# Tail hand-off of the GELU rows (buffer depth, split of the final adds between engines) and start-up phase offsets for the state kernel

A Trainium2 kernel in raw Bass, reviewed for correctness before it was run.

## The reference

~~~python
import numpy as np
import jax
import jax.numpy as jnp
def _softmax(x, axis=-1):
    return jax.nn.softmax(x, axis=axis)
def _gelu(x):
    return jax.nn.gelu(x, approximate=True)
def _silu(x):
    return jax.nn.silu(x)
def _sigmoid(x):
    return jax.nn.sigmoid(x)
def _layernorm(x, axis=-1, eps=1e-05):
    m = jnp.mean(x, axis=axis, keepdims=True)
    v = jnp.var(x, axis=axis, keepdims=True)
    return (x - m) / jnp.sqrt(v + eps)
def _scatter_add(tgt, idx, src, axis=0):
    return tgt.at[idx].add(src)
def _segment_sum(src, seg, n):
    return jax.ops.segment_sum(src, seg, n)
kernel_name = 'mk_adaln_ffn_d2_seqx_r8_3f1e5d'
def setup_inputs(seed: int=0):
    np.random.seed(seed)
    _w = jnp.asarray
    def _rec_inputs():
        import jax
        import jax.numpy as jnp
        _rk = jax.random.key(seed)
        x = -0.0003929 + 0.9999 * jax.random.normal(jax.random.fold_in(_rk, 1), (64, 32, 512), jnp.float32)
        _lenS = 32 - jax.random.randint(jax.random.fold_in(_rk, 7), (64,), 0, max(1, 32 // 4) + 1, jnp.int32)
        _lenS2 = 32 - jax.random.randint(jax.random.fold_in(_rk, 8), (64,), 0, max(1, 32 // 4) + 1, jnp.int32)
        itok_B_78_3631 = jax.random.randint(jax.random.fold_in(_rk, 11), (64,), 78, 454, jnp.int32)
        itok_B_2_6 = jax.random.randint(jax.random.fold_in(_rk, 12), (64,), 2, 7, jnp.int32)
        return (x, itok_B_78_3631, itok_B_2_6)
    x, itok_B_78_3631, itok_B_2_6 = _rec_inputs()
    def _L0_cond_setup():
        import math
        import jax, jax.numpy as jnp
        import numpy as np
        B, H, N, L = (16, 32, 64, 512)
        DT_MIN, DT_MAX = (0.001, 0.1)
        def _get_kernel(log_dt, C, log_A_real, A_imag, length):
            dt = jnp.exp(log_dt)
            Cc = C[..., 0] + 1j * C[..., 1]
            A = -jnp.exp(log_A_real) + 1j * A_imag
            dtA = A * dt[:, None]
            Ct = Cc * (jnp.exp(dtA) - 1.0) / A
            P = dtA[:, :, None] * jnp.arange(length, dtype=jnp.float32)
            K = 2.0 * jnp.einsum('hn,hnl->hl', Ct, jnp.exp(P)).real
            return K
        key = jax.random.key(seed)
        ks = jax.random.split(key, 5)
        u = jax.random.normal(ks[0], (B, H, L), dtype=jnp.float32)
        log_dt = jax.random.uniform(ks[1], (H,), dtype=jnp.float32) * (math.log(DT_MAX) - math.log(DT_MIN)) + math.log(DT_MIN)
        C = jax.random.normal(ks[2], (H, N, 2), dtype=jnp.float32)
        log_A_real = jnp.log(0.5 * jnp.ones((H, N), dtype=jnp.float32))
        A_imag = math.pi * jnp.broadcast_to(jnp.arange(N, dtype=jnp.float32), (H, N))
        D = jax.random.normal(ks[3], (H,), dtype=jnp.float32)
        length = jax.random.randint(ks[4], (B,), 1, L + 1, dtype=jnp.int32)
        return {'u': u, 'log_dt': log_dt, 'C': C, 'log_A_real': log_A_real, 'A_imag': A_imag, 'D': D, 'length': length}
    _L0_cond_all = _L0_cond_setup()
    _L0_cond_in = {k: v for k, v in _L0_cond_all.items() if k in ('log_dt', 'C', 'log_A_real', 'A_imag', 'D')}
    del _L0_cond_all
    def _L0_ffn_setup():
        import jax, jax.numpy as jnp
        import numpy as np
        BS = 128
        FP8_MAX = 448.0
        def act_quant(x):
            T, K = x.shape
            xb = x.reshape(T, K // BS, BS)
            amax = jnp.max(jnp.abs(xb), axis=-1)
            scale = amax / FP8_MAX + 1e-12
            xq = (xb / scale[:, :, None]).reshape(T, K)
            return (xq, scale)
        def linear_dsv3(x, wq, w_scale):
            T, K = x.shape
            N = wq.shape[0]
            xq, xs = act_quant(x)
            xdq = (xq.reshape(T, K // BS, BS) * xs[:, :, None]).reshape(T, K)
            wdq = (wq.reshape(N // BS, BS, K // BS, BS) * w_scale[:, None, :, None]).reshape(N, K)
            return xdq @ wdq.T
        key = jax.random.key(seed)
        ks = jax.random.split(key, 4)
        DIM, INTER = (512, 1792)
        def make_qweight(k, n, m):
            w = jax.random.normal(k, (n, m), dtype=jnp.float32) * 0.02
            wb = w.reshape(n // BS, BS, m // BS, BS)
            amax = jnp.max(jnp.abs(wb), axis=(1, 3))
            scale = amax / FP8_MAX + 1e-12
            wq = (wb / scale[:, None, :, None]).reshape(n, m)
            return (wq, scale)
        x = jax.random.normal(ks[0], (2, 128, DIM), dtype=jnp.float32)
        w1, w1_scale = make_qweight(ks[1], INTER, DIM)
        w3, w3_scale = make_qweight(ks[2], INTER, DIM)
        w2, w2_scale = make_qweight(ks[3], DIM, INTER)
        return {'x': x, 'w1': w1, 'w1_scale': w1_scale, 'w3': w3, 'w3_scale': w3_scale, 'w2': w2, 'w2_scale': w2_scale}
    _L0_ffn_all = _L0_ffn_setup()
    _L0_ffn_in = {k: v for k, v in _L0_ffn_all.items() if k in ('w1', 'w1_scale', 'w3', 'w3_scale', 'w2', 'w2_scale')}
    del _L0_ffn_all
    def _L1_cond_setup():
        import jax, jax.numpy as jnp
        import numpy as np
        B, N, H, F = (4, 64, 512, 1376)
        L, R, RANK = (1, 16, 16)
        SCALE = 0.5
        key = jax.random.key(seed)
        ks = jax.random.split(key, 12)
        nrm = lambda k, shape, fan: jax.random.normal(k, shape, jnp.float32) * fan ** (-0.5)
        inp = {'x': jax.random.normal(ks[0], (B, N, H), jnp.float32), 'W_gate': nrm(ks[1], (F, H), H), 'W_up': nrm(ks[2], (F, H), H), 'W_down': nrm(ks[3], (H, F), F), 'A_gate': nrm(ks[4], (L, R, RANK, H), H), 'B_gate': nrm(ks[5], (L, R, F, RANK), RANK), 'A_up': nrm(ks[6], (L, R, RANK, H), H), 'B_up': nrm(ks[7], (L, R, F, RANK), RANK), 'A_down': nrm(ks[8], (L, R, RANK, F), F), 'B_down': nrm(ks[9], (L, R, H, RANK), RANK), 'lora_indices': jax.random.randint(ks[10], (B,), 0, R), 'layer_idx': 0}
        return inp
    _L1_cond_all = _L1_cond_setup()
    _L1_cond_in = {k: v for k, v in _L1_cond_all.items() if k in ('W_gate', 'W_up', 'W_down', 'A_gate', 'B_gate', 'A_up', 'B_up', 'A_down', 'B_down')}
    del _L1_cond_all
    def _L1_ffn_setup():
        import jax, jax.numpy as jnp
        import numpy as np
        EPS = 1e-05
        def rms_norm(x):
            return x * jax.lax.rsqrt(jnp.mean(x * x, axis=-1, keepdims=True) + EPS)
        def activation_quant(x):
            scale = 127.0 / jnp.clip(jnp.max(jnp.abs(x), axis=-1, keepdims=True), EPS, None)
            return jnp.clip(jnp.round(x * scale), -128.0, 127.0) / scale
        def weight_quant(w):
            scale = 1.0 / jnp.clip(jnp.mean(jnp.abs(w)), EPS, None)
            return jnp.clip(jnp.round(w * scale), -1.0, 1.0) / scale
        key = jax.random.key(seed)
        k1, k2, k3 = jax.random.split(key, 3)
        B, S, D = (4, 256, 512)
        x = jax.random.normal(k1, (B, S, D), dtype=jnp.float32)
        W = jax.random.normal(k2, (D, D), dtype=jnp.float32) * (1.0 / np.sqrt(D))
        b = jax.random.normal(k3, (D,), dtype=jnp.float32) * 0.02
        return {'x': x, 'W': W, 'b': b}
    _L1_ffn_all = _L1_ffn_setup()
    _L1_ffn_in = {k: v for k, v in _L1_ffn_all.items() if k in ('W', 'b')}
    del _L1_ffn_all
    return {'x': x, 'itok_B_78_3631': itok_B_78_3631, 'itok_B_2_6': itok_B_2_6, 'L0_cond_log_dt': _L0_cond_in['log_dt'], 'L0_cond_C': _L0_cond_in['C'], 'L0_cond_log_A_real': _L0_cond_in['log_A_real'], 'L0_cond_A_imag': _L0_cond_in['A_imag'], 'L0_cond_D': _L0_cond_in['D'], 'L0_ffn_w1': _L0_ffn_in['w1'], 'L0_ffn_w1_scale': _L0_ffn_in['w1_scale'], 'L0_ffn_w3': _L0_ffn_in['w3'], 'L0_ffn_w3_scale': _L0_ffn_in['w3_scale'], 'L0_ffn_w2': _L0_ffn_in['w2'], 'L0_ffn_w2_scale': _L0_ffn_in['w2_scale'], 'L1_cond_W_gate': _L1_cond_in['W_gate'], 'L1_cond_W_up': _L1_cond_in['W_up'], 'L1_cond_W_down': _L1_cond_in['W_down'], 'L1_cond_A_gate': _L1_cond_in['A_gate'], 'L1_cond_B_gate': _L1_cond_in['B_gate'], 'L1_cond_A_up': _L1_cond_in['A_up'], 'L1_cond_B_up': _L1_cond_in['B_up'], 'L1_cond_A_down': _L1_cond_in['A_down'], 'L1_cond_B_down': _L1_cond_in['B_down'], 'L1_ffn_W': _L1_ffn_in['W'], 'L1_ffn_b': _L1_ffn_in['b']}
def reference(x, itok_B_78_3631, itok_B_2_6, L0_cond_log_dt, L0_cond_C, L0_cond_log_A_real, L0_cond_A_imag, L0_cond_D, L0_ffn_w1, L0_ffn_w1_scale, L0_ffn_w3, L0_ffn_w3_scale, L0_ffn_w2, L0_ffn_w2_scale, L1_cond_W_gate, L1_cond_W_up, L1_cond_W_down, L1_cond_A_gate, L1_cond_B_gate, L1_cond_A_up, L1_cond_B_up, L1_cond_A_down, L1_cond_B_down, L1_ffn_W, L1_ffn_b):
    import jax
    import jax.numpy as jnp
    def _L0_cond_ref(u, log_dt, C, log_A_real, A_imag, D, length):
        import math
        import jax, jax.numpy as jnp
        import numpy as np
        B, H, N, L = (16, 32, 64, 512)
        DT_MIN, DT_MAX = (0.001, 0.1)
        def _get_kernel(log_dt, C, log_A_real, A_imag, length):
            dt = jnp.exp(log_dt)
            Cc = C[..., 0] + 1j * C[..., 1]
            A = -jnp.exp(log_A_real) + 1j * A_imag
            dtA = A * dt[:, None]
            Ct = Cc * (jnp.exp(dtA) - 1.0) / A
            P = dtA[:, :, None] * jnp.arange(length, dtype=jnp.float32)
            K = 2.0 * jnp.einsum('hn,hnl->hl', Ct, jnp.exp(P)).real
            return K
        Bq, Hq, Lq = u.shape
        K = _get_kernel(log_dt, C, log_A_real, A_imag, Lq)
        n = 2 * Lq
        kf = jnp.fft.rfft(K, n=n)
        uf = jnp.fft.rfft(u, n=n)
        y = jnp.fft.irfft(uf * kf[None], n=n)[..., :Lq]
        y = y + u * D[:, None]
        mask = (jnp.arange(Lq)[None, :] < length[:, None]).astype(u.dtype)
        return y * mask[:, None, :]
    def _L0_ffn_ref(x, w1, w1_scale, w3, w3_scale, w2, w2_scale):
        import jax, jax.numpy as jnp
        import numpy as np
        BS = 128
        FP8_MAX = 448.0
        def act_quant(x):
            T, K = x.shape
            xb = x.reshape(T, K // BS, BS)
            amax = jnp.max(jnp.abs(xb), axis=-1)
            scale = amax / FP8_MAX + 1e-12
            xq = (xb / scale[:, :, None]).reshape(T, K)
            return (xq, scale)
        def linear_dsv3(x, wq, w_scale):
            T, K = x.shape
            N = wq.shape[0]
            xq, xs = act_quant(x)
            xdq = (xq.reshape(T, K // BS, BS) * xs[:, :, None]).reshape(T, K)
            wdq = (wq.reshape(N // BS, BS, K // BS, BS) * w_scale[:, None, :, None]).reshape(N, K)
            return xdq @ wdq.T
        B, S, D = x.shape
        xf = x.reshape(-1, D)
        g = linear_dsv3(xf, w1, w1_scale)
        u = linear_dsv3(xf, w3, w3_scale)
        h = jax.nn.silu(g) * u
        y = linear_dsv3(h, w2, w2_scale)
        return y.reshape(B, S, D)
    def _L1_cond_ref(x, W_gate, W_up, W_down, A_gate, B_gate, A_up, B_up, A_down, B_down, lora_indices, layer_idx):
        import jax, jax.numpy as jnp
        import numpy as np
        B, N, H, F = (4, 64, 512, 1376)
        L, R, RANK = (1, 16, 16)
        SCALE = 0.5
        def lora_add(base, inp, A, B):
            Ab = A[layer_idx][lora_indices]
            Bb = B[layer_idx][lora_indices]
            t = jnp.einsum('bri,bni->bnr', Ab, inp)
            return base + jnp.einsum('bor,bnr->bno', Bb, t) * SCALE
        gate = lora_add(jnp.einsum('bnh,fh->bnf', x, W_gate), x, A_gate, B_gate)
        up = lora_add(jnp.einsum('bnh,fh->bnf', x, W_up), x, A_up, B_up)
        act = jax.nn.silu(gate) * up
        down = lora_add(jnp.einsum('bnf,hf->bnh', act, W_down), act, A_down, B_down)
        return down
    def _L1_ffn_ref(x, W, b):
        import jax, jax.numpy as jnp
        import numpy as np
        EPS = 1e-05
        def rms_norm(x):
            return x * jax.lax.rsqrt(jnp.mean(x * x, axis=-1, keepdims=True) + EPS)
        def activation_quant(x):
            scale = 127.0 / jnp.clip(jnp.max(jnp.abs(x), axis=-1, keepdims=True), EPS, None)
            return jnp.clip(jnp.round(x * scale), -128.0, 127.0) / scale
        def weight_quant(w):
            scale = 1.0 / jnp.clip(jnp.mean(jnp.abs(w)), EPS, None)
            return jnp.clip(jnp.round(w * scale), -1.0, 1.0) / scale
        xn = rms_norm(x)
        xq = xn + jax.lax.stop_gradient(activation_quant(xn) - xn)
        wq = W + jax.lax.stop_gradient(weight_quant(W) - W)
        y = jnp.einsum('bsd,od->bso', xq, wq) + b
        return x + jax.nn.gelu(y, approximate=False)
    x = x + _L0_ffn_ref(_L0_cond_ref(x, L0_cond_log_dt, L0_cond_C, L0_cond_log_A_real, L0_cond_A_imag, L0_cond_D, itok_B_78_3631), L0_ffn_w1, L0_ffn_w1_scale, L0_ffn_w3, L0_ffn_w3_scale, L0_ffn_w2, L0_ffn_w2_scale)
    x = x + _L1_ffn_ref(_L1_cond_ref(x, L1_cond_W_gate, L1_cond_W_up, L1_cond_W_down, L1_cond_A_gate, L1_cond_B_gate, L1_cond_A_up, L1_cond_B_up, L1_cond_A_down, L1_cond_B_down, itok_B_2_6, 0), L1_ffn_W, L1_ffn_b)
    return x
_drawn_inputs = setup_inputs
def setup_inputs(seed=0):
    import zlib
    import numpy as np
    out = dict(_drawn_inputs(seed))
    spreads = {'L0_cond_log_A_real': (-0.6931471824645996, 0.6)}
    factors = {'L0_ffn_w3_scale': 2.916, 'L0_ffn_w2_scale': 3.793, 'L1_ffn_b': 56.248, 'L1_ffn_W': 2.797}
    for name, (base, spread) in spreads.items():
        noise = np.random.default_rng([zlib.crc32(name.encode()), seed]).standard_normal(out[name].shape)
        drawn = base * np.exp(spread * noise) if base else spread * noise
        out[name] = jnp.asarray(drawn.astype(out[name].dtype))
    for name, factor in factors.items():
        out[name] = (out[name] * factor).astype(out[name].dtype)
    return out
~~~

## The kernel before

This version passed the check below.

Parts that the change does not touch are left out, as marked.

~~~python
from contextlib import ExitStack
import numpy as np
import concourse.bass as bass
from concourse import mybir
F32 = mybir.dt.float32
F32R = mybir.dt.float32r
BF16 = mybir.dt.bfloat16
I32 = mybir.dt.int32
ALU = mybir.AluOpType
ACT = mybir.ActivationFunctionType
AX = mybir.AxisListType
P = 128
BATCH, HEADS, L = 64, 32, 512
TOK = BATCH * HEADS
KB = L // P
NT = 4
TT = TOK // NT
HPT = HEADS // NT
BPT = BATCH // NT
F0, F1 = 1792, 1376
NF0 = F0 // P
NF1 = -(-F1 // P)
NC0 = NF0 // 2
NC1 = -(-NF1 // 2)
EXP, RANK = 16, 16
GB = P // RANK
NG = BATCH // GB
NSUB = TOK // P
GT = GB * HEADS
NSTATE = 64
NA, NB = 16, 32
KROW = L + P
YD = 3
MAGIC = float(3 << 22)
LN2_HI, LN2_LO = 0.693359375, -2.12194440e-4
LOG2E = 1.4426950408889634
TWO_PI = 6.283185
EPS = 1e-5
def bc(ap, dim, n):
    ap = ap.unsqueeze(dim)
    shape = list(ap.shape)
    shape[dim] = n
    return ap.to_broadcast(shape)
def build(nc, x_t, par, d_row, length, idx, w0, sc0, w1, tab_a, tab_l, tab_bd, wq, bias, rowbase, out):
    with ExitStack() as top:
        scope = [top]
        def sb(name, shape, dt=F32):
            return scope[0].enter_context(nc.sbuf_tensor(name, shape, dt))
        def sem(name):
            return top.enter_context(nc.semaphore(name))
        krev = nc.dram_tensor("krev", (HEADS, KROW), F32, kind="Internal").ap()
        ps_gu = [top.enter_context(nc.psum_tensor(f"ps_gu{i}", [P, 512], F32))[:] for i in range(3)]
        ps_d = top.enter_context(nc.psum_tensor("ps_d", [P, 4, 512], F32))
        ps_t = top.enter_context(nc.psum_tensor("ps_t", [P, 512], F32))
        G_BANK, U_BANK = (0, 2), (1, 0)
# ... lines 56 to 84 left out
        def by_head(t):
            return t[:].rearrange("p k (b h) -> p k b h", h=HEADS)
        def past(eng, s, n):
            if not (isinstance(n, int) and n == 0):
                eng.wait_ge(s, n)
        def mm3(pe, out_ap, st_hi, st_lo, mv_hi, mv_lo, start, stop, skip=False):
            pe.matmul(out_ap, st_hi, mv_hi, start=start, stop=False, skip_group_check=skip)
# ... lines 92 to 95 left out
        s_x, s_sc0, s_T = sem("s_x"), sem("s_sc0"), sem("s_T")
        s_grid, s_sin, s_theta, s_sf, s_kp, s_ks, s_kz = (sem(n) for n in (
            "s_grid", "s_sin", "s_theta", "s_sf", "s_kp", "s_ks", "s_kz"))
        s_kw = [sem(f"s_kw{i}") for i in range(2)]
        s_step, s_pw, s_mag, s_coef, s_plink, s_T0, s_den = (
# ... lines 101 to 117 left out
        e_w = [sem(f"e_w{i}") for i in range(2)]
        e_zf, e_xs, e_xt, e_y, e_yb, e_gb, e_op, e_od, e_out = (sem(n) for n in (
            "e_zf", "e_xs", "e_xt", "e_y", "e_yb", "e_gb", "e_op", "e_od", "e_out"))
        ss, am, ra, cc, dq = (sb(n, [P, NSUB]) for n in ("ss", "am", "ra", "cc", "dq"))
        with ExitStack() as layer0:
            scope[0] = layer0
            scale0 = sb("scale0", [P, NF0, 12])
            cmask = sb("cmask", [P, KB, BATCH])
            toep = sb("toep", [P, HPT, L])
            ytmp = sb("ytmp", [P, 2, 2, KB * BATCH])
            w_all = sb("w_all", [P, KB * L])
            par_sb = sb("par_sb", [P, 5, HEADS])
            drow = sb("drow", [1, HEADS])
            ixr = sb("ixr", [P, NG], I32)
            rowb = sb("rowb", [P, NG], I32)
            len_i = sb("len_i", [P, BATCH], I32)
            len_f = sb("len_f", [P, BATCH])
            pos = sb("pos", [P, KB, BATCH])
            pow2 = sb("pow2", [P, 9])
            lgrid = sb("lgrid", [P, 64])
            phase = sb("phase", [P, 64])
            dm = sb("dm", [1, HEADS, NB])
            onehot = sb("onehot", [1, NA])
            zero = sb("zero", [HEADS, P])
            k_sb = sb("k_sb", [NA, HEADS, NB])
            e2 = sb("e2", [P, 2, HEADS])
            sm = [sb(f"sm{i}", [P, HEADS]) for i in range(18)]
            pin = sb("pin", [P, 9, HEADS])
            pw = sb("pw", [P, 9, HEADS])
            tmp = [sb(f"tmp{i}", [P, 9 * HEADS]) for i in range(4)]
            kint = sb("kint", [P, 9 * HEADS], I32)
            S = sb("S", [P, HEADS, NA])
            S2 = sb("S2", [P, HEADS, NA])
            Fm = sb("Fm", [P, HEADS, NB])
            trig_small = (sb("sin1", [P, HEADS])[:], sb("sin2", [P, HEADS])[:])
            mag = w_all[:, 0:HEADS * (NA + NB)].rearrange("p (h n) -> p h n", h=HEADS)
            theta = toep[:, 0:4].rearrange("p a n -> p (a n)").rearrange("p (h n) -> p h n", n=64)
            trig = toep[:, 4:8].rearrange("p a n -> p (a n)").rearrange("p (h n) -> p h n", n=64)
            rnd = trig
        pk = ps_d[0:NA, :, 0:HPT * NB].rearrange("a t (h b) -> a t h b", b=NB)
        a_hi4, a_lo4, acc4 = by_head(a_hi), by_head(a_lo), by_head(acc)
        conv_bank = (ps_t[:], ps_gu[2])
# ... lines 160 to 170 left out
        first_bank = [(ps_t[:], ps_gu[2]), (ps_gu[1], ps_gu[0])]
        scope[0] = top
        q_t = sb("q_t", [P, 2, NT, 2 * L], BF16)
        z_new = sb("z_new", [P, 2, TOK])
        zf = z_new[:, :, 0:2 * TT]
        qb = z_new[:].bitcast(BF16)[:, :, 4 * TT:6 * TT]
        with ExitStack() as last_stage:
            scope[0] = last_stage
            yb = sb("yb", [P, YD, L])
        scope[0] = top
        lr_raw = sb("lr_raw", [P, 2, 6 * P])
        junk = sb("junk", [P, 2, L], BF16)
        b_hi = sb("b_hi", [P, 2, 2, 2 * P], F32R)
        ad_hi = sb("ad_hi", [P, 2, 2 * P], F32R)
        ad_lo = sb("ad_lo", [P, 2, 2 * P], F32R)
        b_lo = sb("b_lo", [P, 2, 2, 2 * P], F32R)
        with ExitStack() as last_stage:
            scope[0] = last_stage
            gb = sb("gb", [P, YD, L])
        scope[0] = top
        td = sb("td", [P, TOK])
        CL = NC0 + NC1 - 1
        M1, ML = NC0 * NT, CL * NT
        RL = ML - M1
        tdm = s_act[:, 1]
        bd_raw = raw[:, 1, 0:2]
        bd_hi = gu_hi[:, 1].rearrange("p a k n -> p a (k n)")
        bd_lo = gu_lo[:, 1].rearrange("p a k n -> p a (k n)")
        bias_sb = raw[:, 1, 2]
        x_sum = [dn_f[:, 1], dn_f[:, 3], raw[:, 0, 2]]
        w_q = raw[:, 0, 0:2].rearrange("p a n -> p (a n)").bitcast(BF16).rearrange("p (k n) -> p k n", n=L)
        w_blk = [raw[:, i, 2] for i in range(2)]
        ps_y = [ps_gu[1], ps_gu[0]]
        q_bank = [ps_gu[2].bitcast(BF16), ps_t[:].bitcast(BF16)]
        o_rows = out.rearrange("b h n -> (b h) n")
        def x_tile(a, t, k):
            return a[:, k, :, t * HPT:(t + 1) * HPT]
        def lanes(t):
            return t[:, 0:2].rearrange("p a n -> p (a n)")
        def b_rows(f):
            return lr_raw[:, :, f * 2 * P:(f + 1) * 2 * P]
        def gather(pool, dst, table, group):
            return pool.indirect_dma_start(out=dst, out_offset=None, in_=table,
                                           in_offset=bass.IndirectOffsetOnAxis(ap=group, axis=0))
        with nc.Block() as block:
            @block.sync
            def _(sp):
                sp.dma_start(par_sb[:], par).then_inc(s_par, 16)
                sp.dma_start(drow[:], d_row).then_inc(s_drow, 16)
                sp.dma_start(len_i[:], bass.AP(tensor=length.tensor, offset=0, ap=[[0, P], [1, BATCH]])).then_inc(s_len, 16)
                sp.dma_start(scale0[:].rearrange("p f c -> p (f c)"),
                             bass.AP(tensor=sc0.tensor, offset=0, ap=[[0, P], [1, NF0 * 12]])).then_inc(s_sc0, 16)
                for f in range(2):
                    sp.dma_start(raw[:, f].rearrange("p a n -> p (a n)"), w0[f]).then_inc(s_raw0[f], 16)
                sp.dma_start(acc[:], x_t).then_inc(s_x, 16)
                sp.dma_start(rowb[:], rowbase).then_inc(s_rb, 16)
                with nc.allow_non_contiguous_dma(reason="512 small integers"):
                    for b in range(GB):
                        sp.dma_start(ixr[b * RANK:(b + 1) * RANK, :],
                                     bass.AP(tensor=idx.tensor, offset=b, ap=[[0, RANK], [GB, NG]])).then_inc(s_ix, 16)
                sp.wait_ge(s_grid, 1)
                sp.dma_start(krev[:, L:KROW], zero[:]).then_inc(s_kz, 16)
                for i, hs in enumerate((slice(0, HPT), slice(HPT, HEADS))):
# ... lines 234 to 259 left out
                    sp.wait_ge(s_wld[f], NC0)
                    sp.dma_start(raw[:, f].rearrange("p a n -> p (a n)"), w1[f]).then_inc(s_raw0[f], 16)
                with sp.Fori(NC0, CL) as c:
                    for f in range(2):
                        sp.wait_ge(s_wlg[f], c + 1)
                        sp.wait_ge(s_wld[f], c + 1)
                        sp.dma_start(raw[:, f].rearrange("p a n -> p (a n)"),
                                     w1[bass.ds(c * 2 + (2 + f - 2 * NC0), 1)].rearrange("a p n -> p (a n)")).then_inc(s_raw0[f], 16)
                for f in range(2):
                    sp.wait_ge(s_wlg[f], CL + 1)
                    sp.wait_ge(s_wld[f], CL + 1)
                for k in range(KB):
                    if k >= 2:
                        sp.wait_ge(e_wq, k - 1)
                    sp.dma_start(w_blk[k % 2], wq[:, k]).then_inc(e_w[k % 2], 16)
                sp.wait_ge(e_wq, KB)
                sp.dma_start(bias_sb, bass.AP(tensor=bias.tensor, offset=0, ap=[[0, P], [1, L]])).then_inc(e_b, 16)
                for s in range(NSUB):
                    if s % 4 == 3:
                        sp.wait_ge(e_od, s // 4 + 1)
                    else:
                        sp.wait_ge(e_op, s - s // 4 + 1)
                    sp.dma_start(o_rows[s * P:(s + 1) * P, :], z[:, s]).then_inc(e_out, 16)
                sp.wait_ge(e_out, 16 * NSUB)
            @block.gpsimd
            def _(pool):
                pool.memset(zero[:], 0.0).then_inc(s_grid, 1)
                pool.memset(dm[:], 0.0)
                pool.memset(onehot[:], 0.0)
                for k in range(9):
                    pool.memset(pow2[:, k:k + 1], float(1 << k))
                pool.memset(phase[:, 0:NA], 0.25)
                pool.memset(phase[:, NA:2 * NA], 0.0)
                pool.memset(phase[:, 2 * NA:64], 0.25).then_inc(s_grid, 1)
                pool.iota(lgrid[:, 0:2 * NA], [[0, 2], [-NB, NA]], base=NB * (NA - 1), channel_multiplier=0,
                          allow_small_or_imprecise_dtypes=True)
                pool.iota(lgrid[:, 2 * NA:64], [[-1, NB]], base=NB - 1, channel_multiplier=0,
                          allow_small_or_imprecise_dtypes=True).then_inc(s_grid, 1)
                pool.iota(pos[:], [[P, KB], [0, BATCH]], base=P - 1, channel_multiplier=-1,
                          allow_small_or_imprecise_dtypes=True).then_inc(s_grid, 1)
                def link(ins):
                    pool_chain[0] += 1
                    ins.then_inc(s_plink, 1)
                    pool.wait_ge(s_plink, pool_chain[0])
                def ts(o, i, a, b, op0, op1=None):
                    link(pool.tensor_scalar(o, i, a, b, op0, op1) if op1 is not None
                         else pool.tensor_scalar(o, i, a, 0.0, op0, ALU.add))
                def tt(o, i, j, op):
                    link(pool.tensor_tensor(o, i, j, op))
                def stt(o, i, s, j, op0, op1):
                    ts(t2, i, s, None, op0)
                    tt(o, t2, j, op1)
                def poly_expm1(p, r):
                    ts(p, r, 1.0 / 5040, None, ALU.mult)
                    for c in (1.0 / 720, 1.0 / 120, 1.0 / 24, 1.0 / 6, 0.5, 1.0):
                        stt(p, p, c, r, ALU.add, ALU.mult)
# ... lines 316 to 319 left out
                pool.wait_ge(s_step, 1)
                ts(y, ar, -60.0, 1.0 / 64, ALU.max, ALU.mult)
                poly_expm1(em, y)
                for _ in range(6):
# ... lines 324 to 326 left out
                tt(t0, sh, sh, ALU.mult)
                ts(t0, t0, 2.0, None, ALU.mult)
                tt(nr, em, t0, ALU.mult)
                tt(nr, em, nr, ALU.subtract)
# ... lines 331 to 346 left out
                tt(ci, ci, t0, ALU.add)
                ts(c1[0:64], cr[0:64], 2.0, None, ALU.mult)
                ts(c1[64:P], ci[64:P], -2.0, None, ALU.mult)
                ts(c2[0:64], ci[0:64], -2.0, None, ALU.mult)
# ... lines 351 to 357 left out
                pool.sem_inc(s_mag, 1)
                pool.memset(lmask[:], 0.5).then_inc(s_grid, 1)
                pool.wait_ge(s_grid, 5)
                lm = lmask[:].rearrange("p (b h) -> p b h", h=HEADS)
                pool.affine_select(out=lm, in_=lm, compare_op=ALU.is_ge, fill=0.0, base=0,
                                   pattern=[[-RANK, GB], [0, HEADS]], channel_multiplier=1).then_inc(s_grid, 1)
                pool.wait_ge(s_grid, 6)
                pool.affine_select(out=lm, in_=lm, compare_op=ALU.is_ge, fill=0.0, base=RANK - 1,
                                   pattern=[[RANK, GB], [0, HEADS]], channel_multiplier=-1).then_inc(s_grid, 1)
                pool.memset(ident_f[:], 0.0).then_inc(s_id, 1)
                pool.wait_ge(s_id, 1)
# ... lines 369 to 400 left out
                with pool.Fori(NC0, CL) as c:
                    for t in range(1, NT):
                        pool.wait_ge(r_bl, c * NT + (t - M1))
                        pool.wait_ge(r_lt, c * NT + (t - M1))
                        pool.sem_inc(r_turn, 1)
                        step(t)
                    pool.wait_ge(r_l, c * (32 * NT) + 32 * (NT - M1))
                    pool.sem_inc(r_turn, 1)
                    pool.tensor_scalar(rows[:], rows[:], float(EXP * RANK), 0.0, ALU.add, ALU.add).then_inc(r_next, 1)
                    pool.wait_ge(r_next, c + (1 - NC0))
                    pool.wait_ge(r_bl, c * NT + (NT - M1))
                    pool.wait_ge(r_lt, c * NT + (NT - M1))
                    pool.sem_inc(r_turn, 1)
                    step(0)
                pool.wait_ge(s_wlg[1], CL + 1)
# ... lines 416 to 420 left out
                            pool.wait_ge(e_xt, s - 2)
                        elif s == 2:
                            pool.wait_ge(e_wq, KB)
                        sl = slice(s * P, (s + 1) * P)
                        pool.tensor_tensor(x_sum[s % 3].rearrange("p (k n) -> p k n", k=KB), a_hi[:, :, sl].bitcast(F32),
                                           a_lo[:, :, sl].bitcast(F32), ALU.add).then_inc(e_xs, 1)
                for t in range(1, NT):
                    pool.wait_ge(r_bl, RL + t)
                    pool.wait_ge(r_lt, RL + t)
                    step(t)
                    if t == 2:
                        pool.wait_ge(s_d[1], ML)
                    if t >= 2:
                        x_sums(4 * t - 8, 4 * t - 4)
                    pool.wait_ge(r_bdl, t)
                    lora_down_rows(t)
                x_sums(8, NSUB)
                for s in range(NSUB):
                    if s % 4 == 3:
                        continue
                    pool.wait_ge(e_gb, s + 1)
                    pool.wait_ge(s_ev, ML + s // 4 + 1)
                    pool.tensor_tensor(z[:, s], z[:, s], gb[:, s % YD], ALU.add).then_inc(e_op, 1)
            @block.tensor
            def _(pe):
                pe.wait_ge(s_sf, 4)
                pe.wait_ge(s_grid, 2)
                for t in range(NT):
                    pe.matmul(pk[:, t], onehot[:], dm[:, t * HPT:(t + 1) * HPT, :], start=True, stop=True)
                    for h in range(HPT):
                        last = pe.matmul(pk[:, t, h, :], S[:, t * HPT + h, :], Fm[:, t * HPT + h, :], start=False, stop=True,
                                         skip_group_check=True)
                    last.then_inc(s_kp, 1)
                pe.wait_ge(s_x, 16)
                pe.wait_ge(s_id, 2)
                def conv(t):
                    if t:
                        pe.wait_ge(s_T, 16 * (t + 1))
                    for q in range(4):
                        if t == 0 and q % 2 == 0:
                            pe.wait_ge((s_T0, s_T)[q // 2], 16)
                        j = 4 * t + q
                        bank = conv_bank[q % 2].rearrange("p (i k b) -> p i k b", i=2, k=KB)
                        if j >= 2:
                            pe.wait_ge(s_cmul, j - 1)
                        if q == 1 and t:
                            pe.wait_ge(s_silu[1], t)
                        for i in range(2):
# ... lines 469 to 474 left out
                def chunk(c, first, last_chunk):
                    for t in range(NT):
# ... lines 477 to 479 left out
                        for f in range(2):
                            if t == 0:
                                pe.wait_ge(s_wlg[f], c + 1)
                            if not (first and t == 0):
                                pe.wait_ge((s_mul, s_silu)[f][1], m)
                            for k in range(KB):
# ... lines 486 to 489 left out
                            if f:
                                pe.wait_ge(s_silu[0], m + 1)
                            elif not (first and t == 0):
                                pe.wait_ge(s_mul[0], m)
                            for k in range(KB):
# ... lines 495 to 703 left out
            def _(act):
# ... lines 705 to 707 left out
                act.wait_ge(s_theta, 1)
                act.activation(trig, theta, ACT.Sin, scale=TWO_PI).then_inc(s_sin, 1)
                for t in range(NT):
                    act.wait_ge(s_kp, t + 1)
# ... lines 712 to 856 left out
                def to_bf16(t):
                    for i in range(4):
                        act.wait_ge(e_cl, 4 * t + i + 1)
                        if t == 0:
                            act.wait_ge(s_u[0], ML + 3)
                        else:
                            act.wait_ge(e_tp, 2 * t)
                        at = slice((i % 2) * L, (i % 2 + 1) * L)
# ... lines 865 to 869 left out
                def tile_rows(t):
                    act.wait_ge(q_td, RL + t if t >= 2 else RL + 1)
                    down_rows(ps_gu[2], (t % 2,), RL + t)
                gate(0, ML)
# ... lines 874 to 888 left out
                    if t + 2 < NT:
                        b_split_last(t + 2)
                    if t:
                        to_bf16(t - 1)
                    if t + 1 < NT:
                        bd_split(t + 1)
                    if t == 2:
                        keep_quantised(t - 1)
                    statistics(t)
                    if t in (1, 3):
                        keep_quantised(t - 1)
                    if t + 2 < NT:
                        gate(0, ML + t + 2)
                    if t + 1 < NT:
                        scaled(t)
                def gelu(first, end):
                    for s in range(first, end):
                        act.wait_ge(e_yb, s + 1)
                        if s >= YD:
                            v = s - YD
                            if v % 4 == 3:
                                act.wait_ge(e_od, v // 4 + 1)
                            else:
                                act.wait_ge(e_op, v - v // 4 + 1)
                        act.activation(gb[:, s % YD], yb[:, s % YD], ACT.Gelu).then_inc(e_gb, 1)
                gelu(0, 1)
                scaled(3)
                gelu(1, YD)
                to_bf16(3)
                gelu(YD, 5)
                keep_quantised(3)
                gelu(5, NSUB)
            @block.vector
            def _(dve):
                def link(ins):
                    chain[0] += 1
                    ins.then_inc(s_chain, 1)
                    dve.wait_ge(s_chain, chain[0])
                def ts(o, i, a, b, op0, op1=None):
                    link(dve.tensor_scalar(o, i, a, b, op0, op1) if op1 is not None
                         else dve.tensor_scalar(o, i, a, None, op0))
                def tt(o, i, j, op):
                    link(dve.tensor_tensor(o, i, j, op))
                def stt(o, i, s, j, op0, op1):
                    link(dve.scalar_tensor_tensor(out=o, in0=i, scalar=s, in1=j, op0=op0, op1=op1))
                def poly_expm1(p, r):
                    ts(p, r, 1.0 / 5040, None, ALU.mult)
                    for c in (1.0 / 720, 1.0 / 120, 1.0 / 24, 1.0 / 6, 0.5, 1.0):
                        stt(p, p, c, r, ALU.add, ALU.mult)
                def exp32(o, i, n):
                    xc, k, r, p = (t[:, 0:n] for t in tmp)
                    ki = kint[:, 0:n]
                    ts(xc, i, -87.0, 88.0, ALU.max, ALU.min)
                    ts(k, xc, LOG2E, MAGIC, ALU.mult, ALU.add)
                    ts(k, k, MAGIC, None, ALU.subtract)
                    stt(r, k, -LN2_HI, xc, ALU.mult, ALU.add)
                    stt(r, k, -LN2_LO, r, ALU.mult, ALU.add)
                    poly_expm1(p, r)
                    ts(ki, k, 127.0, float(1 << 23), ALU.add, ALU.mult)
                    stt(o, p, 1.0, ki.bitcast(F32), ALU.add, ALU.mult)
                dve.wait_ge(s_par, 16)
                exp32(e2[:].rearrange("p a h -> p (a h)"), par_sb[:, 0:2].rearrange("p a h -> p (a h)"), 2 * HEADS)
                dt, ea = e2[:, 0], e2[:, 1]
                ai_in, c_re, c_im = par_sb[:, 2], par_sb[:, 3], par_sb[:, 4]
                ar, ai, ut, r0, em, y, nr, ni, den, wr, wi, cr, ci, c1, c2, t0, t1, t2 = (t[:] for t in sm)
                stt(ar, ea, -1.0, dt, ALU.mult, ALU.mult)
                tt(ai, ai_in, dt, ALU.mult)
                ts(ut, ai, 0.15915494309189535, None, ALU.mult)
                ts(r0, ut, MAGIC, MAGIC, ALU.add, ALU.subtract)
                tt(r0, ut, r0, ALU.subtract)
                dve.sem_inc(s_step, 1)
                dve.wait_ge(s_grid, 3)
                link(dve.memset(phase[64:P, 2 * NA:64], 0.0))
                tt(theta, bc(r0, 2, 64), bc(lgrid[:], 1, HEADS), ALU.mult)
                tt(theta, theta, bc(phase[:], 1, HEADS), ALU.add)
                ts(rnd, theta, MAGIC, MAGIC, ALU.add, ALU.subtract)
                dve.tensor_tensor(theta, theta, rnd, ALU.subtract).then_inc(s_theta, 1)
                tt(den, ea, ea, ALU.mult)
                tt(t1, ai_in, ai_in, ALU.mult)
                tt(den, den, t1, ALU.add)
                dve.reciprocal(den, den).then_inc(s_den, 1)
                tt(pin[:], bc(ar, 1, 9), bc(pow2[:], 2, HEADS), ALU.mult)
                exp32(pw[:].rearrange("p a h -> p (a h)"), pin[:].rearrange("p a h -> p (a h)"), 9 * HEADS)
                dve.sem_inc(s_pw, 1)
                link(dve.memset(mag[:, :, NA + NB - 1:NA + NB], 1.0))
                for k in range(5):
                    n, e = 1 << k, NA + NB
                    tt(mag[:, :, e - 2 * n:e - n], mag[:, :, e - n:e], bc(pw[:, k], 2, n), ALU.mult)
                dve.wait_ge(s_sin, 3)
                dve.wait_ge(s_coef, 1)
                tt(S[:], bc(c1, 2, NA), trig[:, :, 0:NA], ALU.mult)
                tt(S2[:], bc(c2, 2, NA), trig[:, :, NA:2 * NA], ALU.mult)
                tt(S[:], S[:], S2[:], ALU.add)
                dve.tensor_tensor(Fm[:], trig[:, :, 2 * NA:64], mag[:, :, NA:NA + NB], ALU.mult).then_inc(s_sf, 1)
                dve.wait_ge(s_mag, 1)
                dve.tensor_tensor(S[:], S[:], mag[:, :, 0:NA], ALU.mult).then_inc(s_sf, 1)
                dve.wait_ge(s_drow, 16)
                dve.tensor_copy(dm[:, :, NB - 1], drow[:]).then_inc(s_sf, 1)
                dve.memset(onehot[:, NA - 1:NA], 1.0).then_inc(s_sf, 1)
                dve.wait_ge(s_len, 16)
                link(dve.tensor_copy(len_f[:], len_i[:]))
                dve.wait_ge(s_grid, 4)
                link(dve.tensor_tensor(cmask[:], pos[:], bc(len_f[:], 1, KB), ALU.is_lt))
                dve.wait_ge(s_sc0, 16)
                for f in range(2):
                    dve.wait_ge(s_raw0[f], 16)
                    w = raw[:, f].rearrange("p a (k n) -> p (a k) n", n=P)
                    dve.tensor_tensor(w, w, bc(scale0[:, f], 2, P), ALU.mult).then_inc(s_wsc[f], 1)
                for f in range(2):
                    dve.wait_ge(s_whg[f], 1)
# ... lines 999 to 1010 left out
                def masked(t):
                    for q in range(4):
# ... lines 1013 to 1016 left out
                        dve.tensor_tensor(ytmp[:, q % 2], conv_bank[q % 2].rearrange("p (i n) -> p i n", i=2),
                                          bc(cmask[:].rearrange("p k b -> p (k b)"), 1, 2), ALU.mult).then_inc(s_cmul, 1)
                        if q:
                            low_half(t, q - 1)
                    low_half(t, 3)
                def chunk(c, first, last_chunk):
                    for t in range(NT):
# ... lines 1024 to 1040 left out
                        if t == 1 and not last_chunk:
                            for f in range(2):
                                dve.wait_ge(s_raw0[f], c * 16 + 32)
                                w = raw[:, f].rearrange("p a (k n) -> p (a k) n", n=P)
                                sc = scale0[:, bass.ds(c * 2 + (2 + f), 1)].rearrange("p a c -> p (a c)")
                                dve.tensor_tensor(w, w, bc(sc, 2, P), ALU.mult).then_inc(s_wsc[f], 1)
                        if last_chunk and t == NT - 1:
                            for u in range(2):
# ... lines 1049 to 1055 left out
                        if last_chunk:
                            for k in range(KB + 1):
                                if k < KB:
                                    v = x_tile(acc4, t, k)
                                    dve.tensor_tensor(v, v, ps_d[:, k].rearrange("p (b h) -> p b h", h=HPT),
                                                      ALU.add).then_inc(s_evk if k < KB - 1 else s_ev, 1)
                                if k:
                                    dve.wait_ge(s_x1h, KB * t + k)
# ... lines 1064 to 1086 left out
                def pair(i, last_pair):
                    for u in range(2):
# ... lines 1089 to 1093 left out
                        dve.tensor_tensor(tm[:, u].rearrange("p (a n) -> p a n", a=2), t_bank[u],
                                          bc(lmask[:], 1, 2), ALU.mult).then_inc(c_tm[u], 1)
                        dve.wait_ge(c_th[u], i + 1)
                        at = bass.ds(i * (2 * GT) + u * GT, GT)
# ... lines 1098 to 1102 left out
                pair(NG // 2 - 1, True)
                def link(ins):
                    chain[0] += 1
                    ins.then_inc(s_chain, 1)
# ... lines 1107 to 1120 left out
                def td_add(t, r):
                    dve.wait_ge(q_td, r + 2)
                    ts = td[:, t * TT:(t + 1) * TT]
                    dve.tensor_tensor(ts, ts, ps_t[:], ALU.add).then_inc(q_tev, 1)
                def b_split(n):
                    for f in range(2):
                        dve.wait_ge(r_bh, n + f + 1)
                        ins = dve.tensor_tensor(b_lo[:, f], b_rows(f), b_hi[:, f].bitcast(F32), ALU.subtract)
                        ins.then_inc(r_bl, 1) if f else ins.then_inc(r_bl0, 1)
                b_split(0)
                dve.wait_ge(v_zero, 1)
# ... lines 1132 to 1163 left out
                def ternary(k):
                    w = w_blk[k % 2]
                    dve.wait_ge(e_w[k % 2], 16 * (k // 2 + 1))
                    link(dve.tensor_scalar(w, w, w_inv[:], MAGIC, ALU.mult, ALU.add))
                    link(dve.tensor_scalar(w, w, MAGIC, 1.0, ALU.subtract, ALU.min))
                    dve.tensor_scalar(w_q[:, k], w, -1.0, None, ALU.max).then_inc(e_wq, 1)
                def factors(t):
                    q = slice(4 * t, 4 * t + 4)
                    dve.wait_ge(e_rt, t + 1)
                    link(dve.reciprocal(ra[:, q], ra[:, q]))
                    link(dve.tensor_tensor(am[:, q], am[:, q], ra[:, q], ALU.mult))
                    link(dve.tensor_scalar(am[:, q], am[:, q], EPS, None, ALU.max))
                    link(dve.reciprocal(cc[:, q], am[:, q]))
                    dve.scalar_tensor_tensor(out=cc[:, q], in0=cc[:, q], scalar=127.0, in1=ra[:, q],
                                             op0=ALU.mult, op1=ALU.mult).then_inc(e_cc, 1)
                    link(dve.tensor_scalar(dq[:, q], am[:, q], wm[:], 1.0 / 127, ALU.mult, ALU.mult))
                def clip(t, subs):
                    for i in subs:
# ... lines 1182 to 1191 left out
                                      ps_d[:].rearrange("p (j i) n -> p j i n", i=2), ALU.add).then_inc(e_zf, 1)
                    if t + 1 < NT:
                        bd_split(t + 1)
                    dve.wait_ge(e_zf, t + 1)
                    dve.tensor_reduce(am[:, 4 * t:4 * t + 4].rearrange("p (j i) -> p j i", i=2), zv, AX.X, ALU.max,
                                      apply_absolute_value=True).then_inc(e_am, 1)
                    dve.wait_ge(e_xt, 4 * t + 4)
                    dve.tensor_tensor(zt.rearrange("p (j i) n -> p j i n", i=2), zv,
                                      ps_d[:].rearrange("p (j i) n -> p j i n", i=2), ALU.add).then_inc(s_ev, 1)
                    factors(t)
                def logits(first, end):
                    for s in range(first, end):
                        dve.wait_ge(e_y, s + 1)
                        if s >= YD:
                            dve.wait_ge(e_gb, s - YD + 1)
                        dve.scalar_tensor_tensor(out=yb[:, s % YD], in0=ps_y[s % 2], scalar=dq[:, s:s + 1], in1=bias_sb,
                                                 op0=ALU.mult, op1=ALU.add).then_inc(e_yb, 1)
                        v = s - YD + 1
                        if v >= 0 and v % 4 == 3:
                            whole(v)
                def whole(s):
                    dve.wait_ge(e_gb, s + 1)
                    dve.tensor_tensor(z[:, s], z[:, s], gb[:, s % YD], ALU.add).then_inc(e_od, 1)
                dve.wait_ge(e_wp, 1)
                link(dve.tensor_scalar(wm[:], ps_gu[2][:, 0:1], 1.0 / (L * L), EPS, ALU.mult, ALU.max))
                dve.reciprocal(w_inv[:], wm[:]).then_inc(e_wm, 1)
                dve.wait_ge(e_wm, 1)
                for k in range(2):
                    ternary(k)
                up(0, ML)
                hidden_low(0, ML)
                down_rows(ps_gu[2], (0,), RL)
                b_split_last(1)
                bd_split(0)
                for t in range(NT):
                    m, r = ML + t, RL + t
                    if t + 1 < NT:
                        up(0, m + 1)
                    td_add(t, r)
                    dve.wait_ge(q_tev, r + 2)
                    if t:
                        dve.wait_ge(r_tdl, t)
                    dve.tensor_tensor(tdm.rearrange("p (g n) -> p g n", g=2),
                                      td[:, t * TT:(t + 1) * TT].rearrange("p (g n) -> p g n", g=2),
                                      bc(lmask[:], 1, 2), ALU.mult).then_inc(r_tdm, 1)
                    dve.wait_ge(r_tdh, t + 1)
                    dve.tensor_tensor(h_lo[:, 1], tdm, h_hi[:, 1].bitcast(F32), ALU.subtract).then_inc(r_tdl, 1)
# ... lines 1239 to 1243 left out
                    if t == 0:
                        for k in range(2, KB):
                            ternary(k)
                    else:
                        clip(t - 1, range(4))
                    if t == NT - 1:
# ... lines 1250 to 1252 left out
                clip(3, range(4))
                logits(2, YD)
                logits(YD, NSUB)
                whole(NSUB - 1)
def kernel(**inputs):
# ... lines 1258 to 1301 left out
    for name, v in lay.items():
        v = np.ascontiguousarray(v)
        arrays["in_" + name] = v
        args.append(nc.dram_tensor("in_" + name, v.shape, mybir.dt.from_np(v.dtype), kind="ExternalInput").ap())
    args.append(nc.dram_tensor("out_0", (BATCH, HEADS, L), F32, kind="ExternalOutput").ap())
# ... lines 1307 to 1310 left out
~~~

## The change

The change gives the GELU output four slots instead of three, so the scalar engine can run one sub-tile further ahead of the final residual adds. It moves one more of those adds (sub-tile 13) to the vector engine near the end, with one helper `wait_whole` naming the semaphore and count for every consumer. At start-up it drops the `phase` table and adds the quarter-turn offset directly to the slices of `theta` that need it, saving Pool memsets and a full-width vector add. A plain increment keeps the later counts of `s_grid` as they were.

~~~diff
--- before.py
+++ after.py
@@ -29,9 +29,10 @@
 GT = GB * HEADS
 NSTATE = 64
 NA, NB = 16, 32
 KROW = L + P
-YD = 3
+YD, GD = 3, 4
+ON_VECTOR = (3, 7, 11, 13, 15)
 MAGIC = float(3 << 22)
 LN2_HI, LN2_LO = 0.693359375, -2.12194440e-4
 LOG2E = 1.4426950408889634
 TWO_PI = 6.283185
@@ -134,9 +135,8 @@
             len_f = sb("len_f", [P, BATCH])
             pos = sb("pos", [P, KB, BATCH])
             pow2 = sb("pow2", [P, 9])
             lgrid = sb("lgrid", [P, 64])
-            phase = sb("phase", [P, 64])
             dm = sb("dm", [1, HEADS, NB])
             onehot = sb("onehot", [1, NA])
             zero = sb("zero", [HEADS, P])
             k_sb = sb("k_sb", [NA, HEADS, NB])
@@ -185,9 +185,9 @@
         ad_lo = sb("ad_lo", [P, 2, 2 * P], F32R)
         b_lo = sb("b_lo", [P, 2, 2, 2 * P], F32R)
         with ExitStack() as last_stage:
             scope[0] = last_stage
-            gb = sb("gb", [P, YD, L])
+            gb = sb("gb", [P, GD, L])
         scope[0] = top
         td = sb("td", [P, TOK])
         CL = NC0 + NC1 - 1
         M1, ML = NC0 * NT, CL * NT
@@ -204,8 +204,14 @@
         q_bank = [ps_gu[2].bitcast(BF16), ps_t[:].bitcast(BF16)]
         o_rows = out.rearrange("b h n -> (b h) n")
         def x_tile(a, t, k):
             return a[:, k, :, t * HPT:(t + 1) * HPT]
+        def wait_whole(eng, s):
+            on_vector = sum(v <= s for v in ON_VECTOR)
+            if s in ON_VECTOR:
+                eng.wait_ge(e_od, on_vector)
+            else:
+                eng.wait_ge(e_op, s + 1 - on_vector)
         def lanes(t):
             return t[:, 0:2].rearrange("p a n -> p (a n)")
         def b_rows(f):
             return lr_raw[:, :, f * 2 * P:(f + 1) * 2 * P]
@@ -274,12 +280,9 @@
                     sp.dma_start(w_blk[k % 2], wq[:, k]).then_inc(e_w[k % 2], 16)
                 sp.wait_ge(e_wq, KB)
                 sp.dma_start(bias_sb, bass.AP(tensor=bias.tensor, offset=0, ap=[[0, P], [1, L]])).then_inc(e_b, 16)
                 for s in range(NSUB):
-                    if s % 4 == 3:
-                        sp.wait_ge(e_od, s // 4 + 1)
-                    else:
-                        sp.wait_ge(e_op, s - s // 4 + 1)
+                    wait_whole(sp, s)
                     sp.dma_start(o_rows[s * P:(s + 1) * P, :], z[:, s]).then_inc(e_out, 16)
                 sp.wait_ge(e_out, 16 * NSUB)
             @block.gpsimd
             def _(pool):
@@ -287,11 +290,9 @@
                 pool.memset(dm[:], 0.0)
                 pool.memset(onehot[:], 0.0)
                 for k in range(9):
                     pool.memset(pow2[:, k:k + 1], float(1 << k))
-                pool.memset(phase[:, 0:NA], 0.25)
-                pool.memset(phase[:, NA:2 * NA], 0.0)
-                pool.memset(phase[:, 2 * NA:64], 0.25).then_inc(s_grid, 1)
+                pool.sem_inc(s_grid, 1)
                 pool.iota(lgrid[:, 0:2 * NA], [[0, 2], [-NB, NA]], base=NB * (NA - 1), channel_multiplier=0,
                           allow_small_or_imprecise_dtypes=True)
                 pool.iota(lgrid[:, 2 * NA:64], [[-1, NB]], base=NB - 1, channel_multiplier=0,
                           allow_small_or_imprecise_dtypes=True).then_inc(s_grid, 1)
@@ -435,13 +436,13 @@
                     pool.wait_ge(r_bdl, t)
                     lora_down_rows(t)
                 x_sums(8, NSUB)
                 for s in range(NSUB):
-                    if s % 4 == 3:
+                    if s in ON_VECTOR:
                         continue
                     pool.wait_ge(e_gb, s + 1)
                     pool.wait_ge(s_ev, ML + s // 4 + 1)
-                    pool.tensor_tensor(z[:, s], z[:, s], gb[:, s % YD], ALU.add).then_inc(e_op, 1)
+                    pool.tensor_tensor(z[:, s], z[:, s], gb[:, s % GD], ALU.add).then_inc(e_op, 1)
             @block.tensor
             def _(pe):
                 pe.wait_ge(s_sf, 4)
                 pe.wait_ge(s_grid, 2)
@@ -903,15 +904,11 @@
                         scaled(t)
                 def gelu(first, end):
                     for s in range(first, end):
                         act.wait_ge(e_yb, s + 1)
-                        if s >= YD:
-                            v = s - YD
-                            if v % 4 == 3:
-                                act.wait_ge(e_od, v // 4 + 1)
-                            else:
-                                act.wait_ge(e_op, v - v // 4 + 1)
-                        act.activation(gb[:, s % YD], yb[:, s % YD], ACT.Gelu).then_inc(e_gb, 1)
+                        if s >= GD:
+                            wait_whole(act, s - GD)
+                        act.activation(gb[:, s % GD], yb[:, s % YD], ACT.Gelu).then_inc(e_gb, 1)
                 gelu(0, 1)
                 scaled(3)
                 gelu(1, YD)
                 to_bf16(3)
@@ -957,11 +954,11 @@
                 ts(r0, ut, MAGIC, MAGIC, ALU.add, ALU.subtract)
                 tt(r0, ut, r0, ALU.subtract)
                 dve.sem_inc(s_step, 1)
                 dve.wait_ge(s_grid, 3)
-                link(dve.memset(phase[64:P, 2 * NA:64], 0.0))
                 tt(theta, bc(r0, 2, 64), bc(lgrid[:], 1, HEADS), ALU.mult)
-                tt(theta, theta, bc(phase[:], 1, HEADS), ALU.add)
+                ts(theta[:, :, 0:NA], theta[:, :, 0:NA], 0.25, None, ALU.add)
+                ts(theta[0:64, :, 2 * NA:64], theta[0:64, :, 2 * NA:64], 0.25, None, ALU.add)
                 ts(rnd, theta, MAGIC, MAGIC, ALU.add, ALU.subtract)
                 dve.tensor_tensor(theta, theta, rnd, ALU.subtract).then_inc(s_theta, 1)
                 tt(den, ea, ea, ALU.mult)
                 tt(t1, ai_in, ai_in, ALU.mult)
@@ -1206,13 +1203,13 @@
                             dve.wait_ge(e_gb, s - YD + 1)
                         dve.scalar_tensor_tensor(out=yb[:, s % YD], in0=ps_y[s % 2], scalar=dq[:, s:s + 1], in1=bias_sb,
                                                  op0=ALU.mult, op1=ALU.add).then_inc(e_yb, 1)
                         v = s - YD + 1
-                        if v >= 0 and v % 4 == 3:
+                        if v in ON_VECTOR:
                             whole(v)
                 def whole(s):
                     dve.wait_ge(e_gb, s + 1)
-                    dve.tensor_tensor(z[:, s], z[:, s], gb[:, s % YD], ALU.add).then_inc(e_od, 1)
+                    dve.tensor_tensor(z[:, s], z[:, s], gb[:, s % GD], ALU.add).then_inc(e_od, 1)
                 dve.wait_ge(e_wp, 1)
                 link(dve.tensor_scalar(wm[:], ps_gu[2][:, 0:1], 1.0 / (L * L), EPS, ALU.mult, ALU.max))
                 dve.reciprocal(w_inv[:], wm[:]).then_inc(e_wm, 1)
                 dve.wait_ge(e_wm, 1)
~~~

## The check

The check is the build for the chip, then a run in the instruction-level simulator with its race detector on. The run must end, and the outputs must be finite and agree with the reference within bounds. The ways it can end:

A. it passes
B. a data race: two accesses to the same memory (SBUF, PSUM or DRAM) that nothing orders, a PSUM bank conflict among them
C. a semaphore race: a wait that different increments can meet, or an increment or clear that is not ordered with a wait and can change what the wait sees
D. deadlock or hang: instructions wait on each other for ever, whether the build finds the cycle, the simulator stops, or the run times out
E. NaN or inf turns up in an output or on the way
F. wrong values: finite, but they differ from the reference by more than the check allows
G. a read of memory that was never written or still holds another tile's data, or an access out of bounds
H. the build refuses the kernel: no space, an operand or instruction that the hardware rules do not allow, or a check of the builder such as low-precision accumulation
I. the chip stops the program with an error

## The review, before the run

**Start-up, `s_grid`.** This deserves the least trust. The second increment used to ride on a memset: `pool.memset(phase[:, 2 * NA:64], 0.25).then_inc(s_grid, 1)`. Pool instructions finish in order here, so value 1 always meant that `zero` was filled.

It is now a bare `pool.sem_inc(s_grid, 1)`, with no wait on any of the twelve memsets before it. The Trainium skill's page "PSUM — Partial Sum Buffer" says semaphore operations run on the sequencer, which waits only for earlier work to be dispatched. An increment there is not a completion signal. The first increment (completion of `pool.memset(zero[:], 0.0)`) and the second are therefore unordered.

Each waiter on `s_grid`:
- SP `sp.wait_ge(s_grid, 1)` guards `sp.dma_start(krev[:, L:KROW], zero[:])`. Either increment can meet it, and only the memset's increment makes the DMA legal.
- PE `wait_ge(s_grid, 2)` no longer proves that `dm` and `onehot` are cleared. PE also waits for `s_sf` 4, and DVE reaches that only after `s_grid` 3, so this is safe.
- DVE waits for 3 and 4, and Pool for 5 and 6, need every earlier increment including the iotas. They are safe.

In practice the memset of `zero` is almost surely done by the time SP arrives, since SP first issues many DMAs. Values should be right, so the question is whether the detector orders a sequencer increment behind an engine's completion. The other visible `sem_inc` calls (`s_step`, `s_pw`, `r_turn`) follow a completed `link` or another wait. None visible shares a semaphore with an engine increment.

**Phase arithmetic.** The old table was 0.25 on columns 0:16, 0 on 16:32, and 0.25 on 32:64 for partitions 0:64 only. The two `ts` calls add the same values to the same places. Both are linked, and `theta` was fully written before. Safe.

**`gb` storage.** It is 4 × 512 × 4 = 8 KiB and shares its address with `td`, also 8 KiB, so the peak does not grow. Slot 3 now covers `td` tile 3. That tile's last shown reader is the `tdm` product at t = 3. `gelu(3)` waits for `e_yb` 4, which DVE raises later in order, and ACT has already consumed that `tdm`. Safe.

**Layer-0 layout.** Removing `phase` moves `dm` through the sine scratch down by 256 bytes. The buffers that move are all consumed during set-up. Low risk, though some allocation lines are hidden.

**Counts.** DVE calls `whole` for 3, 7, 11 and 13 at logits 5, 9, 13 and 15, then `whole(15)`, so `e_od` ends at 5. Pool takes 0, 1, 2, 4, 5, 6, 8, 9, 10, 12, 14, so `e_op` ends at 11. `wait_whole` gives s = 12 → `e_op` 10, s = 13 → `e_od` 4, s = 14 → `e_op` 11, s = 15 → `e_od` 5. All match.

**Slot reuse.** `gelu(s)` waits for `whole(s-4)` before it writes `gb[s % 4]`, and all three users index by `GD`. `yb` keeps three slots, and DVE still waits for `e_gb` s-2 before overwriting one. Safe.

**Deadlock.** `gelu(7)` needs `whole(3)`, which follows logits 5 and needs only `gelu(3)`. `gelu(11)` and `gelu(15)` repeat the pattern with `whole(7)` and `whole(11)`. `whole(13)` follows logits 15 and needs `gelu(13)`, which needs Pool's add 9. There is no cycle, and ACT waits less than before.

**`z[:, 13]` on DVE.** DVE wrote it before the linked `factors(3)`, the same cover that `whole(15)` already had.

Chances: A 38, B 9, C 44, D 2, E 1, F 2, G 2, H 1, I 1.

Forecast: C

## The result

The version failed with a semaphore race.

~~~text
SemaphoreRace: SP (I-69) waits for semaphore $112 s_grid >= 1, which can be met by Pool (I-199) (incremented it to 1) and also by Pool (I-199) (incremented it to 1), Pool (I-211) (incremented it to 2), Pool (I-213) (incremented it to 3), Pool (I-214) (incremented it to 4): on hardware the wait may pass after either.
~~~

## The repair

A later version passed the same check. Against the failing version:

~~~diff
--- before.py
+++ after.py
@@ -284,20 +284,20 @@
                     wait_whole(sp, s)
                     sp.dma_start(o_rows[s * P:(s + 1) * P, :], z[:, s]).then_inc(e_out, 16)
                 sp.wait_ge(e_out, 16 * NSUB)
             @block.gpsimd
             def _(pool):
                 pool.memset(zero[:], 0.0).then_inc(s_grid, 1)
                 pool.memset(dm[:], 0.0)
                 pool.memset(onehot[:], 0.0)
                 for k in range(9):
-                    pool.memset(pow2[:, k:k + 1], float(1 << k))
-                pool.sem_inc(s_grid, 1)
+                    last = pool.memset(pow2[:, k:k + 1], float(1 << k))
+                last.then_inc(s_grid, 1)
                 pool.iota(lgrid[:, 0:2 * NA], [[0, 2], [-NB, NA]], base=NB * (NA - 1), channel_multiplier=0,
                           allow_small_or_imprecise_dtypes=True)
                 pool.iota(lgrid[:, 2 * NA:64], [[-1, NB]], base=NB - 1, channel_multiplier=0,
                           allow_small_or_imprecise_dtypes=True).then_inc(s_grid, 1)
                 pool.iota(pos[:], [[P, KB], [0, BATCH]], base=P - 1, channel_multiplier=-1,
                           allow_small_or_imprecise_dtypes=True).then_inc(s_grid, 1)
                 def link(ins):
                     pool_chain[0] += 1
                     ins.then_inc(s_plink, 1)
~~~

## Why

**The fault.** The change deleted the `phase` table. With it went the Pool instruction that carried the second increment of `s_grid`: `pool.memset(phase[:, 2 * NA:64], 0.25).then_inc(s_grid, 1)`. To keep the later counts, the change put a bare `pool.sem_inc(s_grid, 1)` in its place.

The old increment fired when a Pool memset completed. The new one belongs to no engine instruction and waits for none.

**Who is in the message.** The Pool stream begins with `pool.memset(zero[:], 0.0).then_inc(s_grid, 1)`, then `dm`, `onehot` and nine `pow2` memsets, then the bare increment, then three iotas. Taking one instruction number per call from I-199:
- I-199 is the `zero` memset.
- I-200 and I-201 are the `dm` and `onehot` memsets.
- I-202 to I-210 are the `pow2` memsets.
- I-211 is the `sem_inc`.
- I-212 is the first iota, which has no increment.
- I-213 and I-214 are the iotas that increment `s_grid`.

The increments the tool lists, I-199, I-211, I-213 and I-214, fall exactly on the first four calls in Pool's stream that raise `s_grid`; the `lmask` memset and two `affine_select` calls raise it later.

The waiter, SP I-69, is `sp.wait_ge(s_grid, 1)`, the only wait for 1 in the code shown. It guards `sp.dma_start(krev[:, L:KROW], zero[:])`.

**Order of events.** That wait means "`zero` is filled". In the version before, every increment of `s_grid` in this stretch was a Pool completion, and the `zero` memset was first in Pool's order. Only that memset could take the count from 0 to 1.

After the change, nothing proves that I-211 reaches the semaphore after I-199 has completed, because no semaphore wait holds Pool's sequencer until the memset is done. The count may then become 1 without `zero` being filled. The tool reports two ways to meet the wait: I-199 alone, or a set that also holds I-211, I-213 and I-214.

**The repair.** It keeps the last `pow2` memset as `last` and writes `last.then_inc(s_grid, 1)` in place of the bare increment. The second count again comes from the completion of a Pool engine instruction issued after the `zero` memset.

The Trainium skill's GPSIMD page says an instruction completes only when all eight cores are done, and that each core starts the next instruction after finishing its share of the one before. So completion of the last `pow2` memset implies completion of the `zero` memset. The first increment to arrive is I-199 again, and the total stays the same for the waits on 2 to 6.

This cures the ordering and does not merely quiet the checker. It adds no wait and no instruction.

**What has nothing to do with it.** The repair touches only these lines. The four-slot `gb`, `ON_VECTOR`, `wait_whole` and the new `theta` additions are unchanged in the version that passed.

**What is not settled.** The message does not say why I-213 and I-214 stand in the second group, since both follow I-199 on Pool. It names only the wait for 1. Whether the waits for 2 or 3 would also have been refused is not shown.

## On a chip

The Trainium skill's PSUM page says a sequencer increment can fire while an earlier engine instruction is still running, so in principle SP could copy an unfilled `zero` into the padding of `krev`. Eleven further memsets separate the `zero` memset from the `sem_inc`, the skill gives GPSIMD a queue depth of 8, and SP issues many DMAs before its wait. Harm therefore looks unlikely in practice, and no chip run is shown.

## The review in hindsight

The review named the cause and chose the right letter. The deciding step was to ask of the replaced increment what it had stood for: "It is now a bare `pool.sem_inc(s_grid, 1)`, with no wait on any of the twelve memsets before it." It then went through the waiters and singled out SP's wait for 1: "Either increment can meet it, and only the memset's increment makes the DMA legal." That is the wait the tool named.

It also kept two questions apart: whether the values would come out right, and whether the order is proven. On this point it left open how the detector treats a sequencer increment, and it kept a large share for a pass. The areas it cleared (phase additions, `gb` depth, `e_op` and `e_od` counts, slot reuse) are unchanged in the version that passed. One small slip is that its list of the other visible `sem_inc` calls leaves out `pool.sem_inc(s_mag, 1)`, which plays no part in the message.

## What to carry to other kernels

When an instruction that carries a semaphore increment is deleted, look for another engine instruction to carry it, and check that its completion still implies the work that each wait on that semaphore stands for; a bare `sem_inc` does not carry that meaning. A sequencer increment with no wait or explicit drain before it does not show that earlier engine work is done. If it shares a semaphore with completion increments, list every wait on that semaphore and ask which increment could arrive first. A total that still adds up does not keep a low threshold tied to the event it stood for.
